# A change to a kernel

A Trainium2 kernel in raw Bass. Each change is traced through the code before it is run; then its result is given, and at the end why.

## The inputs

From the reference program:

~~~python
kernel_name = 'mk_conv_seq_d2_conv_nchw128_r2_345388'
~~~

The reference program's inputs, by name, type and shape:

~~~text
x: float32 [8, 64, 64, 64]
L0_conv_gn_g: float32 [64]
L0_conv_gn_b: float32 [64]
L0_conv_ciw: float32 [64, 64]
L0_conv_cib: float32 [64]
L0_conv_pe: float32 [1000, 64]
L0_conv_ln1g: float32 [64]
L0_conv_ln1b: float32 [64]
L0_conv_wq: float32 [64, 64]
L0_conv_bq: float32 [64]
L0_conv_wk: float32 [64, 64]
L0_conv_bk: float32 [64]
L0_conv_wv: float32 [64, 64]
L0_conv_bv: float32 [64]
L0_conv_win: float32 [192, 64]
L0_conv_bin_: float32 [192]
L0_conv_wout: float32 [64, 64]
L0_conv_bout: float32 [64]
L0_conv_ln2g: float32 [64]
L0_conv_ln2b: float32 [64]
L0_conv_w1: float32 [128, 64]
L0_conv_b1: float32 [128]
L0_conv_w2: float32 [128, 64]
L0_conv_b2: float32 [128]
L0_conv_w3: float32 [64, 128]
L0_conv_b3: float32 [64]
L0_conv_cow: float32 [64, 64]
L0_conv_cob: float32 [64]
L1_conv_w1: float32 [64, 64, 3, 3]
L1_conv_b1: float32 [64]
L1_conv_w2: float32 [64, 64, 3, 3]
L1_conv_b2: float32 [64]
~~~

## The kernel

This version passes the check below. Parts that the changes do not touch are left out, as marked.

~~~python
import concourse.bass as bass
from concourse import mybir
from contextlib import ExitStack
B, C, HW = 8, 64, 64
HEADS = 8
HD = C // HEADS
HID = 2 * C
PIX = HW * HW
TILE = 2 * HW
TILES = PIX // TILE
PAIRS = B // 2
P = 2 * C
SLOTS = HW // 2 + 1
PADW = HW + 2
STEPS = 3
H_STEP = 1.0 / 3.0
TAPS = 3
POOL_I = 3
F32, F32R = mybir.dt.float32, mybir.dt.float32r
ALU, ACT, AX = mybir.AluOpType, mybir.ActivationFunctionType, mybir.AxisListType
K_ID, K_CEN, K_GRP, K_MEAN, K_END = 0, P, 2 * P, 3 * P, 3 * P + 2
def wait(eng, sem, n):
    if isinstance(n, int) and n <= 0:
        return
    eng.wait_ge(sem, n)
def setup_weights(nc, d, s, top):
    with ExitStack() as ctx:
        def sb(name, shape, dt=F32):
            return ctx.enter_context(nc.sbuf_tensor(name, shape, dt))
        def ps(name, shape):
            return ctx.enter_context(nc.psum_tensor(name, shape, F32))
        def sem(name):
            return ctx.enter_context(nc.semaphore(name))
# ... lines 34 to 74 left out
        ident, center = top["consts"][:, K_ID:K_ID + P], top["consts"][:, K_CEN:K_CEN + P]
# ... lines 76 to 99 left out
        at = {}
        block = ctx.enter_context(nc.Block())
        def x_pair(p):
            return d["x"][2 * p:2 * p + 2].rearrange("b c h w -> (b c) (h w)")
# ... lines 104 to 106 left out
            def link(ins, name=None):
                n[0] += 1
                ins.then_inc(dve_done, 1)
                dve.wait_ge(dve_done, n[0])
                if name:
                    at[name] = n[0]
# ... lines 113 to 128 left out
            link(dve.tensor_copy(top["cowT"][:, :], pt[1][:, C:2 * C]))
            for k in range(2):
                link(dve.tensor_copy(cowrep[:, k, :], pt[1][0:C, C:2 * C]), "cowT")
# ... lines 132 to 134 left out
            link(dve.tensor_copy(top["w2T"][:, :], pt[2][:, HID:2 * HID]), "w1raw")
# ... lines 136 to 151 left out
            link(dve.tensor_copy(top["w3T"][:, :], pt[1][:, 0:C]))
            dve.wait_ge(pe_done, 9)
            link(dve.tensor_tensor(top["cols"][:, 4:5], pt[2][:, 0:1], top["cols"][:, 4:5], ALU.add))
            link(dve.tensor_tensor(top["cols"][:, 2:3], pt[2][:, 8:9], top["cols"][:, 2:3], ALU.add))
            link(dve.tensor_scalar(top["cols"][:, 8:9], top["cols"][:, 7:8], H_STEP, None, ALU.mult), "small")
# ... lines 157 to 199 left out
        @block.sync
        def _(sp):
            for k, (dst, src) in enumerate(loads):
                if k % 2 == 0:
                    sp.dma_start(dst, src).then_inc(loaded, 16)
            for p in range(PAIRS):
                if p >= 2:
                    sp.wait_ge(dve_done, at[f"x{p - 2}"])
                sp.dma_start(xst[p % 2][:, :], x_pair(p)).then_inc(xin[p % 2], 16)
            sp.wait_ge(dve_done, at["beta"])
            sp.dma_start(top["wcat"][C:C + 1, :, :], beta[:, :]).then_inc(beta_moved, 16)
            sp.wait_ge(beta_moved, 16)
        @block.scalar
        def _(act):
            for k, (dst, src) in enumerate(loads):
                if k % 2 == 1:
                    act.dma_start(dst, src).then_inc(loaded, 16)
        @block.gpsimd
        def _(pool):
            pool.wait_ge(dve_done, at["gvar"])
            pool.tensor_tensor(ga[:, :], gvar[:, :], gexp[:, :], ALU.pow).then_inc(rs_ready, 1)
        @block.tensor
        def _(pe):
            def need(name):
                pe.wait_ge(dve_done, at[name])
            pe.wait_ge(loaded, all_loaded)
            for t in range(3):
                m = pe.transpose(pt[0][0:C, C * t:C * (t + 1)], win[:, t, :], ident[0:C, 0:C])
            m.then_inc(pe_done, 1)
            pe.transpose(pt[1][:, 0:C], wout2[:, :, :].rearrange("p a b -> p (a b)"), ident[0:C, 0:C])
            pe.transpose(pt[1][0:C, 2 * C:2 * C + B], pen[:, :], ident[0:B, 0:B])
            pe.transpose(pt[1][:, C:2 * C], cow2[:, :, :].rearrange("p a b -> p (a b)"),
                         ident[0:C, 0:C]).then_inc(pe_done, 1)
            pe.transpose(pt[2][:, 0:HID], w1n[:, :, :].rearrange("p a b -> p (a b)"), ident)
            pe.transpose(pt[2][:, HID:2 * HID], w2n[:, :, :].rearrange("p a b -> p (a b)"),
                         ident).then_inc(pe_done, 1)
            need("wiT")
            for t in range(3):
                m = pe.matmul(pt[3][0:C, C * t:C * (t + 1)], wqkv[:, t, :], wiT[:, t, :], start=True, stop=True)
            m.then_inc(pe_done, 1)
            need("rq")
            pe.matmul(pt[4][0:C, 0:3 * C], center[0:C, 0:C], rqg[:, :], start=True, stop=True).then_inc(pe_done, 1)
            pe.matmul(pt[5][:, 0:3 * C], reps[:, 0, :], rq[:, :], start=True, stop=False)
            for t in range(3):
                pe.matmul(pt[5][:, C * t:C * (t + 1)], reps[:, 1 + t, :], wiT[:, t, :], start=False, stop=False)
            pe.matmul(pt[5][:, 0:3 * C], ones1[:, :], binr[:, :], start=False, stop=True).then_inc(pe_done, 1)
            need("basis")
            pe.matmul(pt[0][0:C, 0:4 * C], ciw[:, :], basis[:, :], start=True, stop=True).then_inc(pe_done, 1)
            need("cowT")
            pe.matmul(pt[1][:, 0:C], w3n[:, :], top["cowT"][0:C, :], start=True, stop=True).then_inc(pe_done, 1)
            need("w1raw")
            pe.matmul(pt[2][:, 0:1], cowrep[:, :, :].rearrange("p a b -> p (a b)"), vec[:, B3:B3 + 1],
                      start=True, stop=True)
            pe.matmul(pt[2][:, 8:9], w1raw[0:C, :], vec[:, LN2B:LN2B + 1], start=True, stop=True)\
                .then_inc(pe_done, 1)
            for k in range(2):
                need(f"cw{k}")
                if k:
                    need("cwout0")
                for ky in range(TAPS):
                    for kx in range(TAPS):
                        m = pe.transpose(pt[3 + ky][:, C * kx:C * (kx + 1)],
                                         cw2[:, TAPS * ky + kx, :, :].rearrange("p a b -> p (a b)"), ident[0:C, 0:C])
                m.then_inc(pe_done, 1)
            need("means")
            pe.matmul(pt[6][:, 0:PAIRS], group, means[:, :], start=True, stop=True).then_inc(pe_done, 1)
            need("wvar")
            for k, src in enumerate((means, wvar)):
                for e in range(2):
                    m = pe.matmul(pt[7][0:C, B * k + PAIRS * e:B * k + PAIRS * (e + 1)], group[:, C * e:C * (e + 1)],
                                  src[:, :], start=True, stop=True)
            m.then_inc(pe_done, 1)
            need("gb")
            pe.matmul(pt[0][0:C, 0:B], wall[:, 0:C], gb[:, :], start=True, stop=True).then_inc(pe_done, 1)
            need("cvec")
            pe.matmul(pt[1][0:B, 0:4 * C], cvec[:, :], basis[:, :], start=True, stop=True).then_inc(pe_done, 1)
def attention_block(nc, d, top):
    with ExitStack() as ctx:
        def sb(name, shape, dt=F32):
            return ctx.enter_context(nc.sbuf_tensor(name, shape, dt))
        def ps(name, shape):
            return ctx.enter_context(nc.psum_tensor(name, shape, F32))
        def sem(name):
            return ctx.enter_context(nc.semaphore(name))
        N = PAIRS * TILE
        S = B * B * HEADS
        raw = [sb(f"raw{k}", [P, B, 4 * C]) for k in range(2)]
        qkv = [sb(f"qkv{k}", [P, B, 3 * C]) for k in range(2)]
        xr = [sb(f"xr{k}", [P, B, HW]) for k in range(2)]
        prod1 = sb("prod1", [P, HD, S])
        prod2 = sb("prod2", [P, B, B * C])
# ... lines 291 to 297 left out
        shifted = sb("shifted", [P, S])
        exps = sb("exps", [P, S])
        den = sb("den", [P, C])
        rden = sb("rden", [P, C])
        attn = sb("attn", [P, S])
        z = sb("z", [P, N])
        z1 = sb("z1", [P, N])
        cen2 = sb("cen2", [P, N])
        sq2 = sb("sq2", [P, N])
        tn2 = sb("tn2", [P, N])
        gel = [sb(f"gel{e}", [P, N]) for e in range(2)]
        gated = [sb(f"gated{e}", [P, N]) for e in range(2)]
        q_ps = [ps(f"q_ps{k}", [P, 2, 4 * C]) for k in range(2)]
        b2 = ps("b2", [P, 512])
        b3 = ps("b3", [P, 512])
        b4 = ps("b4", [P, 512])
        b5 = ps("b5", [P, 512])
        b6 = ps("b6", [P, 512])
        b7 = ps("b7", [P, 512])
        xt_in = [sem("xt_in0"), sem("xt_in1")]
        xr_in = [sem("xr_in0"), sem("xr_in1")]
        qkv_mm, scoresT_mm, scores_mm, av_mm = sem("qkv_mm"), sem("scoresT_mm"), sem("scores_mm"), sem("av_mm")
        z1_mm, cen2_mm, g_mm, var2_mm = sem("z1_mm"), sem("cen2_mm"), sem("g_mm"), sem("var2_mm")
        rstd2_mm, a_mm, out_mm = sem("rstd2_mm"), sem("a_mm"), sem("out_mm")
        raw_out, scoresT_out, z_out, z1_out = sem("raw_out"), sem("scoresT_out"), sem("z_out"), sem("z1_out")
        sq2_out, cen2_out, exp_out, gelu_out = sem("sq2_out"), sem("cen2_out"), sem("exp_out"), sem("gelu_out")
        stats_done, tiny_done, smax_done, shift_done = sem("stats_done"), sem("tiny_done"), sem("smax_done"), sem("shift_done")
        den_done, rden_done, qkv_done, p1_dve = sem("den_done"), sem("rden_done"), sem("qkv_done"), sem("p1_dve")
        p2_dve, tn2_done, gated_done, x_done = sem("p2_dve"), sem("tn2_done"), sem("gated_done"), sem("x_done")
        var2_done = sem("var2_done")
        rstd1_done, rstd2_done, attn_done = sem("rstd1_done"), sem("rstd2_done"), sem("attn_done")
        p1_pool, p2_pool = sem("p1_pool"), sem("p2_pool")
        ident, center = top["consts"][:, K_ID:K_ID + P], top["consts"][:, K_CEN:K_CEN + P]
        cmean = top["consts"][:, K_MEAN:K_MEAN + 2]
        cols = top["cols"]
        ND, NP = B - POOL_I, POOL_I
        x_flat = d["x"].rearrange("b c h w -> c b (h w)")
        x_rows = d["x"].rearrange("b c h w -> c b h w")
        xs = top["xs"]
        def p1_product(eng, k, i):
            v = qkv[k]
            q = v[:, i, 0:C].rearrange("p (e h) -> p e h", h=HEADS).unsqueeze(2).broadcast_to([P, HD, B, HEADS])
            kk = v[:, :, C:2 * C].rearrange("p j (e h) -> p e j h", h=HEADS)
            out = prod1[:, :, C * i:C * (i + 1)].rearrange("p e (j h) -> p e j h", h=HEADS)
            return eng.tensor_tensor(out, q, kk, ALU.mult)
        def p2_product(eng, k, j):
            a = attn[:, :].rearrange("p (i j h) -> p j i h", i=B, j=B)[:, j].unsqueeze(3).broadcast_to([P, B, HEADS, HD])
            v = qkv[k][:, j, 2 * C:3 * C].rearrange("p (h e) -> p h e", h=HEADS).unsqueeze(1).broadcast_to([P, B, HEADS, HD])
            out = prod2[:, j, :].rearrange("p (i h e) -> p i h e", i=B, h=HEADS)
            return eng.tensor_tensor(out, a, v, ALU.mult)
        def pe_qkv(pe, t, k, g):
            if g == 0:
                pe.wait_ge(xt_in[k], 16 * ((t - k) // 2 + 1) if isinstance(t, int) else (t - k) * 8 + 16)
            wait(pe, raw_out, 4 * t + g - 1)
            for e in range(2):
                m = pe.matmul(q_ps[g % 2][:, e, :], top["xt"][k][:, 2 * g + e, :], top["wcat"][:, 2 * g + e, :],
                              start=True, stop=True)
            m.then_inc(qkv_mm, 1)
        def pe_scores_t(pe, t):
            wait(pe, p1_dve, ND * (t + 1))
            wait(pe, p1_pool, NP * (t + 1))
            wait(pe, tn2_done, t - 1)
            for blk in range(4):
                for e in range(HD):
                    m = pe.matmul(b2[:, P * blk:P * (blk + 1)], prod1[:, e, P * blk:P * (blk + 1)], ident,
                                  start=(e == 0), stop=(e == HD - 1), is_transpose=True)
            m.then_inc(scoresT_mm, 1)
        def pe_scores(pe, t):
            wait(pe, scoresT_out, t + 1)
            wait(pe, shift_done, t)
            for blk in range(4):
                m = pe.transpose(b3[:, P * blk:P * (blk + 1)], scoresT[:, blk, :], ident)
            m.then_inc(scores_mm, 1)
        def pe_av(pe, t):
            wait(pe, p2_dve, ND * (t + 1))
            wait(pe, p2_pool, NP * (t + 1))
            wait(pe, gated_done, 2 * t - 1)
            for p in range(PAIRS):
                for j in range(B):
                    m = pe.matmul(b4[:, TILE * p:TILE * (p + 1)], prod2[:, j, P * p:P * (p + 1)], ident,
                                  start=(j == 0), stop=(j == B - 1), is_transpose=True)
            m.then_inc(av_mm, 1)
        def pe_z1(pe, t, k):
            wait(pe, z_out, t + 1)
            wait(pe, x_done, 4 * t)
            pe.matmul(b5[:, :], top["woutT"][:, :], z[:, :], start=True, stop=False)
            for p in range(PAIRS):
                m = pe.matmul(b5[:, TILE * p:TILE * (p + 1)], traw[k][:, 2 * p:2 * p + 2, :], ident,
                              start=False, stop=(p == PAIRS - 1), is_transpose=True)
            m.then_inc(z1_mm, 1)
        traw = [sb(f"traw{k}", [P, B, C]) for k in range(2)]
        def pe_center(pe, t):
            wait(pe, z1_out, t + 1)
            pe.matmul(b4[:, :], center, z1[:, :], start=True, stop=True).then_inc(cen2_mm, 1)
        def pe_g(pe, t, e):
            if e == 0:
                wait(pe, gated_done, 2 * t)
            half = slice(C * e, C * e + C)
            pe.matmul((b6, b7)[e][:, :], top["w2T"][half, :], z1[half, :], start=True, stop=True).then_inc(g_mm, 1)
        def pe_var2(pe, t):
            wait(pe, sq2_out, t + 1)
            for p in range(PAIRS):
                m = pe.matmul(b2[:, 2 * p:2 * p + 2], sq2[:, TILE * p:TILE * (p + 1)], cmean, start=True, stop=True)
            m.then_inc(var2_mm, 1)
        def pe_rstd2(pe, t):
            wait(pe, rrep_done, t + 1)
            for p in range(PAIRS):
                m = pe.transpose(b2[:, TILE * p:TILE * (p + 1)],
                                 rrep[:, 2 * p:2 * p + 2, :].rearrange("p a b -> p (a b)"), ident)
            m.then_inc(rstd2_mm, 1)
        rrep = sb("rrep", [P, B, C])
        rrep_done = sem("rrep_done")
        def pe_a(pe, t, e):
            if e == 0:
                wait(pe, tn2_done, t + 1)
            wait(pe, gelu_out, 2 * t + e + 1)
            half = slice(C * e, C * e + C)
            pe.matmul((b4, b6)[e][:, :], top["w1T"][half, :], tn2[half, :], start=True, stop=True).then_inc(a_mm, 1)
        def rows(ap, r):
            return ap.rearrange("p (q r w) -> p r q w", q=PAIRS, r=2)[:, r]
        def pe_cow(pe, t, e):
            half = slice(C * e, C * e + C)
            for r in range(2):
                dst = slice(C * (1 - r), C * (1 - r) + C)
                pe.matmul((b5, b7)[e][dst, 0:PAIRS * HW], top["cowT"][half, :], rows(z1[half, :], r),
                          start=True, stop=False)
        def pe_out(pe, t, e):
            wait(pe, gated_done, 2 * t + e + 1)
            for r in range(2):
                dst = slice(C * (1 - r), C * (1 - r) + C)
                m = pe.matmul((b5, b7)[e][dst, 0:PAIRS * HW], top["w3T"][:, :], rows(gated[e][:, :], r),
                              start=False, stop=True)
            m.then_inc(out_mm, 1)
        def act_raw(act, t, k, g):
            wait(act, qkv_mm, 4 * t + g + 1)
            if g == 0:
                wait(act, z1_mm, t - 1)
                wait(act, qkv_done, B * (t - 1))
            act.activation(traw[k][:, 2 * g:2 * g + 2, :], q_ps[g % 2][:, :, 0:C], ACT.Identity)
            act.activation(raw[k][:, 2 * g:2 * g + 2, C:4 * C], q_ps[g % 2][:, :, C:4 * C], ACT.Identity)\
                .then_inc(raw_out, 1)
        def act_scores_t(act, t):
            wait(act, scoresT_mm, t + 1)
            wait(act, scores_mm, t)
            act.activation(scoresT[:, :, :].rearrange("p a b -> p (a b)"), b2[:, :], ACT.Identity).then_inc(scoresT_out, 1)
        def act_z(act, t):
            wait(act, av_mm, t + 1)
            wait(act, z1_mm, t)
            act.activation(z[:, :], b4[:, :], ACT.Identity).then_inc(z_out, 1)
        def act_z1(act, t):
            wait(act, z1_mm, t + 1)
            act.activation(z1[:, :], b5[:, :], ACT.Identity, bias=cols[:, 1:2]).then_inc(z1_out, 1)
        def act_center(act, t):
            wait(act, cen2_mm, t + 1)
            wait(act, var2_mm, t)
            wait(act, tn2_done, t)
            act.activation(sq2[:, :], b4[:, :], ACT.Square).then_inc(sq2_out, 1)
            act.activation(cen2[:, :], b4[:, :], ACT.Identity).then_inc(cen2_out, 1)
        def act_exp(act, t):
            wait(act, shift_done, t + 1)
            wait(act, attn_done, t)
            wait(act, den_done, t)
            act.activation(exps[:, :], shifted[:, :], ACT.Exp, scale=float(HD) ** -0.5).then_inc(exp_out, 1)
        def act_gelu(act, t, e):
            wait(act, g_mm, 2 * t + e + 1)
            wait(act, gated_done, 2 * t + e - 1)
            act.activation(gel[e][:, :], (b6, b7)[e][:, :], ACT.Gelu, bias=cols[:, 3:4]).then_inc(gelu_out, 1)
        def dve_softmax_max(dve, t):
            wait(dve, scores_mm, t + 1)
            wait(dve, shift_done, t)
            view = b3[:, :].rearrange("p (i j h) -> p i h j", i=B, j=B)
            dve.tensor_reduce(smax[:, :].rearrange("p (i h) -> p i h", i=B), view, AX.X, ALU.max).then_inc(smax_done, 1)
            wait(dve, smax_done, t + 1)
            wait(dve, exp_out, t)
            top_of = smax[:, :].rearrange("p (i h) -> p i h", i=B).unsqueeze(2).broadcast_to([P, B, B, HEADS])
            dve.tensor_tensor(shifted[:, :].rearrange("p (i j h) -> p i j h", i=B, j=B),
                              b3[:, :].rearrange("p (i j h) -> p i j h", i=B, j=B), top_of, ALU.subtract)\
                .then_inc(shift_done, 1)
        def dve_softmax_sum(dve, t):
            wait(dve, exp_out, t + 1)
            wait(dve, rden_done, t)
            dve.tensor_reduce(den[:, :].rearrange("p (i h) -> p i h", i=B),
                              exps[:, :].rearrange("p (i j h) -> p i h j", i=B, j=B), AX.X, ALU.add).then_inc(den_done, 1)
            wait(dve, den_done, t + 1)
            wait(dve, attn_done, t)
            dve.reciprocal(rden[:, :], den[:, :]).then_inc(rden_done, 1)
        def dve_stats(dve, t, k, g):
            wait(dve, raw_out, 4 * t + g + 1)
            if g == 0:
                wait(dve, tiny_done, 5 * t)
            for i in (2 * g, 2 * g + 1):
                dve.bn_stats(st1[:, i, :], traw[k][:, i, :]).then_inc(stats_done, 1)
        def dve_var1(dve, t):
            wait(dve, stats_done, B * (t + 1))
            wait(dve, rstd1_done, t)
            dve.tensor_tensor(tiny[:, 0, :], st1[:, :, 1], st1[:, :, 4], ALU.subtract).then_inc(tiny_done, 1)
            dve.tensor_tensor(tiny[:, 1, :], st1[:, :, 2], st1[:, :, 5], ALU.add).then_inc(tiny_done, 1)
            wait(dve, tiny_done, 5 * t + 2)
            dve.scalar_tensor_tensor(tiny[:, 2, :], tiny[:, 0, :], C / 4.0, tiny[:, 0, :], ALU.mult, ALU.mult)\
                .then_inc(tiny_done, 1)
            wait(dve, tiny_done, 5 * t + 3)
            dve.tensor_tensor(tiny[:, 2, :], tiny[:, 2, :], tiny[:, 1, :], ALU.add).then_inc(tiny_done, 1)
            wait(dve, tiny_done, 5 * t + 4)
            dve.tensor_scalar(tiny[:, 3, :], tiny[:, 2, :], 1.0 / C, 1e-5, ALU.mult, ALU.add).then_inc(tiny_done, 1)
        def dve_qkv(dve, t, k):
            wait(dve, rstd1_done, t + 1)
            wait(dve, p2_pool, NP * (t - 1))
            wait(dve, p2_dve, ND * (t - 1))
            for i in range(B):
                dve.scalar_tensor_tensor(qkv[k][:, i, :], raw[k][:, i, C:4 * C], rstd1[:, i:i + 1], top["brep"][:, :],
                                         ALU.mult, ALU.add).then_inc(qkv_done, 1)
        def dve_p1(dve, t, k):
            wait(dve, qkv_done, B * (t + 1))
            wait(dve, scoresT_mm, t)
            for i in range(ND):
                p1_product(dve, k, i).then_inc(p1_dve, 1)
        def dve_rrep(dve, t):
            wait(dve, rstd2_done, t + 1)
            wait(dve, rstd2_mm, t)
            dve.tensor_scalar(rrep[:, :, :], rstd2[:, :].unsqueeze(2).broadcast_to([P, B, C]), 1.0, None, ALU.mult)\
                .then_inc(rrep_done, 1)
        def dve_p2(dve, t, k, js):
            wait(dve, attn_done, t + 1)
            wait(dve, av_mm, t)
            for j in js:
                p2_product(dve, k, j).then_inc(p2_dve, 1)
        def dve_var2(dve, t):
            wait(dve, var2_mm, t + 1)
            wait(dve, rstd2_done, t)
            dve.tensor_scalar(var2[:, :], b2[:, 0:B], 1e-5, None, ALU.add).then_inc(var2_done, 1)
        def dve_tn2(dve, t):
            wait(dve, rstd2_mm, t + 1)
            wait(dve, cen2_out, t + 1)
            wait(dve, a_mm, 2 * t)
            dve.tensor_tensor(tn2[:, :], b2[:, :], cen2[:, :], ALU.mult).then_inc(tn2_done, 1)
        def dve_gated(dve, t, e):
            wait(dve, a_mm, 2 * t + e + 1)
            wait(dve, gelu_out, 2 * t + e + 1)
            wait(dve, out_mm, 2 * t + e - 1)
            dve.scalar_tensor_tensor(gated[e][:, :], (b4, b6)[e][:, :], cols[:, 2:3], gel[e][:, :], ALU.add, ALU.mult)\
                .then_inc(gated_done, 1)
        def dve_x(dve, t, k):
            if isinstance(t, int):
                dve.wait_ge(xr_in[k], 32 * ((t - k) // 2 + 1))
            else:
                dve.wait_ge(xr_in[k], (t - k) * 16 + 32)
            for e in range(2):
                wait(dve, out_mm, 2 * t + e + 1)
                for r in range(2):
                    half = slice(C * (1 - r), C * (1 - r) + C)
                    dve.scalar_tensor_tensor(
                        xs[half, e::2, bass.ds(t + r, 1), :].rearrange("p q s w -> p q (s w)"),
                        (b5, b7)[e][half, 0:PAIRS * HW].rearrange("p (q w) -> p q w", q=PAIRS),
                        cols[half, 4:5], xr[k][half, e::2, :], ALU.add, ALU.add).then_inc(x_done, 1)
        def pool_rstd1(pool, t):
            wait(pool, tiny_done, 5 * t + 5)
            wait(pool, qkv_done, B * t)
            pool.tensor_tensor(rstd1[:, :], tiny[:, 3, :], top["half"][:, :], ALU.pow).then_inc(rstd1_done, 1)
        def pool_attn(pool, t):
            wait(pool, rden_done, t + 1)
            wait(pool, p2_dve, ND * t)
            wait(pool, p2_pool, NP * t)
            r = rden[:, :].rearrange("p (i h) -> p i h", i=B).unsqueeze(2).broadcast_to([P, B, B, HEADS])
            pool.tensor_tensor(attn[:, :].rearrange("p (i j h) -> p i j h", i=B, j=B),
                               exps[:, :].rearrange("p (i j h) -> p i j h", i=B, j=B), r, ALU.mult).then_inc(attn_done, 1)
        def pool_p2(pool, t, k, js):
            wait(pool, attn_done, t + 1)
            wait(pool, av_mm, t)
            for j in js:
                p2_product(pool, k, j).then_inc(p2_pool, 1)
        def pool_rstd2(pool, t):
            wait(pool, var2_done, t + 1)
            wait(pool, rrep_done, t)
            pool.tensor_tensor(rstd2[:, :], var2[:, :], top["half"][:, :], ALU.pow).then_inc(rstd2_done, 1)
        def pool_p1(pool, t, k):
            wait(pool, qkv_done, B * (t + 1))
            wait(pool, scoresT_mm, t)
            for i in range(ND, B):
                p1_product(pool, k, i).then_inc(p1_pool, 1)
        def sp_xt(sp, t, k):
            wait(sp, qkv_mm, 4 * (t - 1))
            src = x_flat[:, :, bass.ds(t * TILE, TILE)]
            sp.dma_start(top["xt"][k][0:C, :, :], src).then_inc(xt_in[k], 16)
        def sp_xr(sp, t, k):
            wait(sp, x_done, 4 * (t - 1))
            for r in range(2):
                half = slice(C * (1 - r), C * (1 - r) + C)
                sp.dma_start(xr[k][half, :, :],
                             x_rows[:, :, bass.ds(2 * t + r, 1), :].rearrange("c b r w -> c b (r w)")).then_inc(xr_in[k], 16)
        def pe_iteration(pe, t, k, fin, mid, new):
            if fin:
                pe_av(pe, t)
            if mid:
                pe_scores_t(pe, t + 1)
            if fin:
                pe_z1(pe, t, k)
            if mid:
                pe_scores(pe, t + 1)
            if new:
                for g in range(3):
                    pe_qkv(pe, t + 2, k, g)
            if fin:
                pe_center(pe, t)
            if new:
                pe_qkv(pe, t + 2, k, 3)
            if fin:
                pe_g(pe, t, 0)
                pe_var2(pe, t)
                pe_g(pe, t, 1)
                pe_cow(pe, t, 0)
                pe_rstd2(pe, t)
                pe_a(pe, t, 0)
                pe_a(pe, t, 1)
                pe_cow(pe, t, 1)
                pe_out(pe, t, 0)
                pe_out(pe, t, 1)
        def act_iteration(act, t, k, fin, mid, new):
            if fin:
                act_z(act, t)
            if mid:
                act_scores_t(act, t + 1)
            if fin:
                act_z1(act, t)
            if new:
                act_raw(act, t + 2, k, 0)
                act_raw(act, t + 2, k, 1)
            if mid:
                act_exp(act, t + 1)
            if fin:
                act_center(act, t)
            if new:
                act_raw(act, t + 2, k, 2)
                act_raw(act, t + 2, k, 3)
            if fin:
                act_gelu(act, t, 0)
                act_gelu(act, t, 1)
        def dve_iteration(dve, t, k, fin, mid, new):
            if mid:
                dve_softmax_max(dve, t + 1)
            if new:
                dve_stats(dve, t + 2, k, 0)
                dve_stats(dve, t + 2, k, 1)
            if mid:
                dve_softmax_sum(dve, t + 1)
            if new:
                dve_stats(dve, t + 2, k, 2)
                dve_stats(dve, t + 2, k, 3)
                dve_var1(dve, t + 2)
            if fin:
                dve_var2(dve, t)
            if mid:
                dve_p2(dve, t + 1, 1 - k, range(0, 2))
            if fin:
                dve_rrep(dve, t)
            if mid:
                dve_p2(dve, t + 1, 1 - k, range(2, ND))
            if fin:
                dve_tn2(dve, t)
            if new:
                dve_qkv(dve, t + 2, k)
            if fin:
                dve_gated(dve, t, 0)
                dve_gated(dve, t, 1)
            if new:
                dve_p1(dve, t + 2, k)
            if fin:
                dve_x(dve, t, k)
        def pool_iteration(pool, t, k, fin, mid, new):
            if mid:
                pool_attn(pool, t + 1)
            if new:
                pool_rstd1(pool, t + 2)
            if fin:
                pool_rstd2(pool, t)
            if mid:
                pool_p2(pool, t + 1, 1 - k, range(ND, B))
            if new:
                pool_p1(pool, t + 2, k)
        def sp_iteration(sp, t, k, fin, mid, new):
            if new:
                if not isinstance(t, int) or t + 4 < TILES:
                    sp_xt(sp, t + 4, k)
                sp_xr(sp, t + 2, k)
        def run(eng, iteration):
            for t in range(-2, 2):
                iteration(eng, t, t % 2, t >= 0, t >= -1, True)
            with eng.Fori(1, TILES // 2 - 2) as pair:
                for k in range(2):
                    iteration(eng, pair * 2 + k, k, True, True, True)
            for t in range(TILES - 4, TILES):
                iteration(eng, t, t % 2, True, t + 1 < TILES, t + 2 < TILES)
        block = ctx.enter_context(nc.Block())
        @block.tensor
        def _(pe):
            run(pe, pe_iteration)
        @block.scalar
        def _(act):
            run(act, act_iteration)
        @block.vector
        def _(dve):
            run(dve, dve_iteration)
        @block.gpsimd
        def _(pool):
            run(pool, pool_iteration)
        @block.sync
        def _(sp):
            sp_xt(sp, 0, 0)
            sp_xt(sp, 1, 1)
            run(sp, sp_iteration)
def conv_steps(nc, d, top):
    with ExitStack() as ctx:
        def sb(name, shape, dt=F32):
            return ctx.enter_context(nc.sbuf_tensor(name, shape, dt))
        def sem(name):
            return ctx.enter_context(nc.semaphore(name))
        xs, cols = top["xs"], top["cols"]
        a_hi, a_lo = (sb(n, [P, SLOTS, PADW], F32R) for n in ("a_hi", "a_lo"))
        m_hi, m_lo = (sb(n, [P, SLOTS + 1, PADW], F32R) for n in ("m_hi", "m_lo"))
        RING = 3
        evac = [sb(f"evac{k}", [P, 8, HW]) for k in range(RING)]
        result = sb("result", [P, SLOTS, HW])
        banks = [ctx.enter_context(nc.psum_tensor(f"conv{k}", [P, 8, HW], F32)) for k in range(8)]
        zeroed, conv_mm, evac_out, split_x, split_m = sem("zeroed"), sem("conv_mm"), sem("evac_out"), sem("split_x"), sem("split_m")
        x_added, hi_done, result_done, stored = sem("x_added"), sem("hi_done"), sem("result_done"), sem("stored")
        QA = [(8 * q, 8) for q in range(4)] + [(SLOTS - 1, 1)]
        QM = [(8 * q, 8) for q in range(4)]
        PER_STEP = len(QA) + len(QM)
        PER_IMAGE = STEPS * PER_STEP
        tiles = [(s, c, q) for s in range(STEPS) for c in range(2) for q in range(len((QM, QA)[c]))]
        NA, NM = len(QA), len(QM)
        def bank_free(n):
            before = [k for k in range(n) if k % 8 == n % 8]
            return before[-1] + 1 if before else [k for k in range(PER_IMAGE) if k % 8 == n % 8][-1] + 1 - PER_IMAGE
        def pe_image(pe, img, first):
            for n, (s, c, q) in enumerate(tiles):
                base = img * PER_IMAGE
                need = bank_free(n)
                if not (first and need <= 0):
                    pe.wait_ge(evac_out, base + need)
                if c == 0:
# ... lines 738 to 751 left out
                m.then_inc(conv_mm, 1)
        def act_image(act, img, first):
            for n, (s, c, q) in enumerate(tiles):
                act.wait_ge(conv_mm, img * PER_IMAGE + n + 1)
                s0, cnt = (QM, QA)[c][q]
                if not (first and n < RING):
                    act.wait_ge(*freed(img, n))
                if c == 0:
                    act.activation(evac[n % RING][:, 0:cnt, :], banks[n % 8][:, 0:cnt, :], ACT.Relu,
                                   bias=cols[:, 6:7]).then_inc(evac_out, 1)
                else:
                    act.activation(evac[n % RING][:, 0:cnt, :], banks[n % 8][:, 0:cnt, :], ACT.Identity,
                                   bias=cols[:, 8:9], scale=H_STEP).then_inc(evac_out, 1)
        def freed(img, n):
            k = n - RING
            back = 0 if k >= 0 else 1
            s, c, q = tiles[k % PER_IMAGE]
            if c == 0:
                return split_m, (img * (NM * STEPS)) + (NM * s + q + 1 - back * NM * STEPS)
            return x_added, (img * (XA * STEPS)) + (XA * s + adds(q + 1) - back * XA * STEPS)
        XA = NA + 1
        def adds(q):
            return q + 1 if q else 0
        def split(dve, src, hi, lo, img, count, what):
            dve.tensor_scalar(hi, src, 1.0, None, ALU.mult).then_inc(hi_done, 1)
            dve.wait_ge(hi_done, count)
            dve.tensor_tensor(lo, src, hi.bitcast(F32), ALU.subtract).then_inc(what, 1)
        HI = (NA + NM) * STEPS
        def x_of(img, s0, cnt):
            return xs[:, bass.ds(img, 1), s0:s0 + cnt, :].rearrange("p b s w -> p (b s) w")
        def first_split(dve, img, n0):
            for q, (s0, cnt) in enumerate(QA):
                split(dve, x_of(img, s0, cnt), a_hi[:, s0:s0 + cnt, 1:1 + HW], a_lo[:, s0:s0 + cnt, 1:1 + HW],
                      img, img * HI + (n0 + q + 1), split_x)
        def dve_image(dve, img, last):
            h = NA
            x_adds = 0
            for n, (s, c, q) in enumerate(tiles):
# ... lines 790 to 804 left out
                for part, p0, pc in parts:
                    x_adds += 1
                    xv = xs[part, bass.ds(img, 1), p0:p0 + pc, :].rearrange("p b s w -> p (b s) w")
                    dve.tensor_tensor(xv, xv, evac[n % RING][part, p0 - s0:p0 - s0 + pc, :], ALU.add).then_inc(x_added, 1)
                dve.wait_ge(x_added, img * (XA * STEPS) + x_adds)
                if s < STEPS - 1:
# ... lines 811 to 819 left out
        STORED = 16 * 2 * NM
        def sp_image(sp, img):
            for q in range(NM):
                sp.wait_ge(result_done, img * NA + q + 2)
                s0 = 8 * q
                sp.dma_start(out[bass.ds(img, 1), 0, :, s0:s0 + 8, :].rearrange("b c p w -> (b c) p w"),
                             result[C:P, s0:s0 + 8, :]).then_inc(stored, 16)
                sp.dma_start(out[bass.ds(img, 1), 1, :, s0:s0 + 8, :].rearrange("b c p w -> (b c) p w"),
                             result[0:C, s0 + 1:s0 + 9, :]).then_inc(stored, 16)
        block = ctx.enter_context(nc.Block())
        @block.tensor
        def _(pe):
            pe.wait_ge(zeroed, 6)
            pe_image(pe, 0, True)
            with pe.Fori(1, B) as img:
                pe_image(pe, img, False)
        @block.scalar
        def _(act):
            act_image(act, 0, True)
            with act.Fori(1, B) as img:
                act_image(act, img, False)
        @block.vector
        def _(dve):
            for t in (a_hi, a_lo, m_hi, m_lo):
                dve.memset(t[:, :, :].bitcast(F32), 0.0).then_inc(zeroed, 1)
            dve.memset(xs[0:C, :, 0, :], 0.0).then_inc(zeroed, 1)
            dve.memset(xs[C:P, :, SLOTS - 1, :], 0.0).then_inc(zeroed, 1)
            dve.wait_ge(zeroed, 6)
            first_split(dve, 0, 0)
            dve_image(dve, 0, False)
            with dve.Fori(1, B - 1) as img:
                dve_image(dve, img, False)
            dve_image(dve, B - 1, True)
        @block.sync
        def _(sp):
            with sp.Fori(0, B) as img:
                sp_image(sp, img)
            sp.wait_ge(stored, STORED * B)
def program(nc, d):
    with ExitStack() as ctx:
        def sb(name, shape, dt=F32):
            return ctx.enter_context(nc.sbuf_tensor(name, shape, dt))
        top = {
            "consts": sb("consts", [P, K_END]),
            "cols": sb("cols", [P, 9]),
            "half": sb("half", [P, B]),
            "xt": [sb(f"xt{k}", [C + 1, B, TILE]) for k in range(2)],
            "wcat": sb("wcat", [C + 1, B, 4 * C]),
# ... lines 868 to 872 left out
            "xs": sb("xs", [P, B, SLOTS, HW]),
# ... lines 874 to 877 left out
_INS = ["x"] + ["L0_conv_" + n for n in (
    "gn_g gn_b ciw cib pe ln1g ln1b wq bq wk bk wv bv win bin_ wout bout ln2g ln2b w1 b1 w2 b2 w3 b3 cow cob").split()] \
    + ["L1_conv_" + n for n in "w1 b1 w2 b2".split()]
def kernel(**inputs):
# ... lines 882 to 888 left out
        half = slice(C * k, C * k + C)
# ... lines 890 to 895 left out
    for name in _INS:
        a = np.ascontiguousarray(inputs[name])
        arrays[f"in_{name}"] = a
        d[name] = nc.dram_tensor(f"in_{name}", a.shape, mb.dt.from_np(a.dtype), kind="ExternalInput").ap()
    arrays["in_consts"] = consts
    d["consts"] = nc.dram_tensor("in_consts", consts.shape, mb.dt.float32, kind="ExternalInput").ap()
    d["out"] = nc.dram_tensor("out_y", (B, C, HW, HW), mb.dt.float32, kind="ExternalOutput").ap()
# ... lines 903 to 906 left out
~~~

## The check

Each version is built for the chip and then run in the instruction-level simulator with its race detector on. The run must end, and the outputs must be finite and agree with the reference within bounds. A version can fail by a data race, a semaphore race, a deadlock, NaN or inf, wrong values, a read of memory that it has not written, or a refusal by the build. The simulator fills memory that was never written with NaN and refuses most reads of bytes that still belong to an earlier tile.

## Change 1, to the kernel above

~~~diff
--- before.py
+++ after.py
@@ -301,7 +301,7 @@
         rden = sb("rden", [P, C])
         attn = sb("attn", [P, S])
         z = sb("z", [P, N])
-        z1 = sb("z1", [P, N])
+        z1 = [sb(f"z1_{k}", [P, N]) for k in range(2)]
         cen2 = sb("cen2", [P, N])
         sq2 = sb("sq2", [P, N])
         tn2 = sb("tn2", [P, N])
@@ -334,6 +334,8 @@
         x_flat = d["x"].rearrange("b c h w -> c b (h w)")
         x_rows = d["x"].rearrange("b c h w -> c b h w")
         xs = top["xs"]
+        def upto(n):
+            return min(n, TILES) if isinstance(n, int) else n
         def p1_product(eng, k, i):
             v = qkv[k]
             q = v[:, i, 0:C].rearrange("p (e h) -> p e h", h=HEADS).unsqueeze(2).broadcast_to([P, HD, B, HEADS])
@@ -365,13 +367,14 @@
         def pe_scores(pe, t):
             wait(pe, scoresT_out, t + 1)
             wait(pe, shift_done, t)
+            wait(pe, gelu_out, 2 * (t - 1))
             for blk in range(4):
                 m = pe.transpose(b3[:, P * blk:P * (blk + 1)], scoresT[:, blk, :], ident)
             m.then_inc(scores_mm, 1)
         def pe_av(pe, t):
             wait(pe, p2_dve, ND * (t + 1))
             wait(pe, p2_pool, NP * (t + 1))
-            wait(pe, gated_done, 2 * t - 1)
+            wait(pe, gated_done, 2 * t - 3)
             for p in range(PAIRS):
                 for j in range(B):
                     m = pe.matmul(b4[:, TILE * p:TILE * (p + 1)], prod2[:, j, P * p:P * (p + 1)], ident,
@@ -379,28 +382,32 @@
             m.then_inc(av_mm, 1)
         def pe_z1(pe, t, k):
             wait(pe, z_out, t + 1)
-            wait(pe, x_done, 4 * t)
+            wait(pe, x_done, 4 * (t - 1))
             pe.matmul(b5[:, :], top["woutT"][:, :], z[:, :], start=True, stop=False)
             for p in range(PAIRS):
                 m = pe.matmul(b5[:, TILE * p:TILE * (p + 1)], traw[k][:, 2 * p:2 * p + 2, :], ident,
                               start=False, stop=(p == PAIRS - 1), is_transpose=True)
             m.then_inc(z1_mm, 1)
         traw = [sb(f"traw{k}", [P, B, C]) for k in range(2)]
-        def pe_center(pe, t):
+        def pe_center(pe, t, k):
             wait(pe, z1_out, t + 1)
-            pe.matmul(b4[:, :], center, z1[:, :], start=True, stop=True).then_inc(cen2_mm, 1)
-        def pe_g(pe, t, e):
+            pe.matmul(b4[:, :], center, z1[k][:, :], start=True, stop=True).then_inc(cen2_mm, 1)
+        def pe_g(pe, t, k, e):
             if e == 0:
                 wait(pe, gated_done, 2 * t)
+            else:
+                wait(pe, shift_done, upto(t + 2))
             half = slice(C * e, C * e + C)
-            pe.matmul((b6, b7)[e][:, :], top["w2T"][half, :], z1[half, :], start=True, stop=True).then_inc(g_mm, 1)
+            pe.matmul((b6, b3)[e][:, :], top["w2T"][half, :], z1[k][half, :], start=True, stop=True).then_inc(g_mm, 1)
         def pe_var2(pe, t):
             wait(pe, sq2_out, t + 1)
+            wait(pe, tn2_done, t)
             for p in range(PAIRS):
                 m = pe.matmul(b2[:, 2 * p:2 * p + 2], sq2[:, TILE * p:TILE * (p + 1)], cmean, start=True, stop=True)
             m.then_inc(var2_mm, 1)
         def pe_rstd2(pe, t):
             wait(pe, rrep_done, t + 1)
+            wait(pe, var2_done, t + 1)
             for p in range(PAIRS):
                 m = pe.transpose(b2[:, TILE * p:TILE * (p + 1)],
                                  rrep[:, 2 * p:2 * p + 2, :].rearrange("p a b -> p (a b)"), ident)
@@ -410,23 +417,24 @@
         def pe_a(pe, t, e):
             if e == 0:
                 wait(pe, tn2_done, t + 1)
-            wait(pe, gelu_out, 2 * t + e + 1)
+                wait(pe, cen2_out, upto(t + 2))
+            else:
+                wait(pe, gelu_out, 2 * t + 1)
+                wait(pe, x_done, 4 * t)
             half = slice(C * e, C * e + C)
             pe.matmul((b4, b6)[e][:, :], top["w1T"][half, :], tn2[half, :], start=True, stop=True).then_inc(a_mm, 1)
         def rows(ap, r):
             return ap.rearrange("p (q r w) -> p r q w", q=PAIRS, r=2)[:, r]
-        def pe_cow(pe, t, e):
+        def out_of(e, r):
+            return (b5, b7)[e][C * (1 - r):C * (1 - r) + C, 0:PAIRS * HW]
+        def pe_cow(pe, t, k, e):
             half = slice(C * e, C * e + C)
             for r in range(2):
-                dst = slice(C * (1 - r), C * (1 - r) + C)
-                pe.matmul((b5, b7)[e][dst, 0:PAIRS * HW], top["cowT"][half, :], rows(z1[half, :], r),
-                          start=True, stop=False)
+                pe.matmul(out_of(e, r), top["cowT"][half, :], rows(z1[k][half, :], r), start=True, stop=False)
         def pe_out(pe, t, e):
             wait(pe, gated_done, 2 * t + e + 1)
             for r in range(2):
-                dst = slice(C * (1 - r), C * (1 - r) + C)
-                m = pe.matmul((b5, b7)[e][dst, 0:PAIRS * HW], top["w3T"][:, :], rows(gated[e][:, :], r),
-                              start=False, stop=True)
+                m = pe.matmul(out_of(e, r), top["w3T"][:, :], rows(gated[e][:, :], r), start=False, stop=True)
             m.then_inc(out_mm, 1)
         def act_raw(act, t, k, g):
             wait(act, qkv_mm, 4 * t + g + 1)
@@ -444,9 +452,9 @@
             wait(act, av_mm, t + 1)
             wait(act, z1_mm, t)
             act.activation(z[:, :], b4[:, :], ACT.Identity).then_inc(z_out, 1)
-        def act_z1(act, t):
+        def act_z1(act, t, k):
             wait(act, z1_mm, t + 1)
-            act.activation(z1[:, :], b5[:, :], ACT.Identity, bias=cols[:, 1:2]).then_inc(z1_out, 1)
+            act.activation(z1[k][:, :], b5[:, :], ACT.Identity, bias=cols[:, 1:2]).then_inc(z1_out, 1)
         def act_center(act, t):
             wait(act, cen2_mm, t + 1)
             wait(act, var2_mm, t)
@@ -461,7 +469,7 @@
         def act_gelu(act, t, e):
             wait(act, g_mm, 2 * t + e + 1)
             wait(act, gated_done, 2 * t + e - 1)
-            act.activation(gel[e][:, :], (b6, b7)[e][:, :], ACT.Gelu, bias=cols[:, 3:4]).then_inc(gelu_out, 1)
+            act.activation(gel[e][:, :], (b6, b3)[e][:, :], ACT.Gelu, bias=cols[:, 3:4]).then_inc(gelu_out, 1)
         def dve_softmax_max(dve, t):
             wait(dve, scores_mm, t + 1)
             wait(dve, shift_done, t)
@@ -506,10 +514,10 @@
             for i in range(B):
                 dve.scalar_tensor_tensor(qkv[k][:, i, :], raw[k][:, i, C:4 * C], rstd1[:, i:i + 1], top["brep"][:, :],
                                          ALU.mult, ALU.add).then_inc(qkv_done, 1)
-        def dve_p1(dve, t, k):
+        def dve_p1(dve, t, k, images):
             wait(dve, qkv_done, B * (t + 1))
             wait(dve, scoresT_mm, t)
-            for i in range(ND):
+            for i in images:
                 p1_product(dve, k, i).then_inc(p1_dve, 1)
         def dve_rrep(dve, t):
             wait(dve, rstd2_done, t + 1)
@@ -547,8 +555,8 @@
                     half = slice(C * (1 - r), C * (1 - r) + C)
                     dve.scalar_tensor_tensor(
                         xs[half, e::2, bass.ds(t + r, 1), :].rearrange("p q s w -> p q (s w)"),
-                        (b5, b7)[e][half, 0:PAIRS * HW].rearrange("p (q w) -> p q w", q=PAIRS),
-                        cols[half, 4:5], xr[k][half, e::2, :], ALU.add, ALU.add).then_inc(x_done, 1)
+                        out_of(e, r).rearrange("p (q w) -> p q w", q=PAIRS), cols[half, 4:5], xr[k][half, e::2, :],
+                        ALU.add, ALU.add).then_inc(x_done, 1)
         def pool_rstd1(pool, t):
             wait(pool, tiny_done, 5 * t + 5)
             wait(pool, qkv_done, B * t)
@@ -584,54 +592,66 @@
                 half = slice(C * (1 - r), C * (1 - r) + C)
                 sp.dma_start(xr[k][half, :, :],
                              x_rows[:, :, bass.ds(2 * t + r, 1), :].rearrange("c b r w -> c b (r w)")).then_inc(xr_in[k], 16)
-        def pe_iteration(pe, t, k, fin, mid, new):
-            if fin:
+        def pe_iteration(pe, t, k, new, mid, cur, old):
+            if cur:
                 pe_av(pe, t)
+            if old:
+                pe_rstd2(pe, t - 1)
+            if cur:
+                pe_z1(pe, t, k)
             if mid:
                 pe_scores_t(pe, t + 1)
-            if fin:
-                pe_z1(pe, t, k)
+            if new:
+                pe_qkv(pe, t + 2, k, 0)
             if mid:
                 pe_scores(pe, t + 1)
             if new:
-                for g in range(3):
-                    pe_qkv(pe, t + 2, k, g)
-            if fin:
-                pe_center(pe, t)
+                pe_qkv(pe, t + 2, k, 1)
+                pe_qkv(pe, t + 2, k, 2)
+            if cur:
+                pe_center(pe, t, k)
             if new:
                 pe_qkv(pe, t + 2, k, 3)
-            if fin:
-                pe_g(pe, t, 0)
+            if old:
+                pe_a(pe, t - 1, 0)
+                pe_a(pe, t - 1, 1)
+                pe_cow(pe, t - 1, 1 - k, 0)
+                pe_cow(pe, t - 1, 1 - k, 1)
+                pe_out(pe, t - 1, 0)
+                pe_out(pe, t - 1, 1)
+            if cur:
+                pe_g(pe, t, k, 0)
                 pe_var2(pe, t)
-                pe_g(pe, t, 1)
-                pe_cow(pe, t, 0)
-                pe_rstd2(pe, t)
-                pe_a(pe, t, 0)
-                pe_a(pe, t, 1)
-                pe_cow(pe, t, 1)
-                pe_out(pe, t, 0)
-                pe_out(pe, t, 1)
-        def act_iteration(act, t, k, fin, mid, new):
-            if fin:
+                pe_g(pe, t, k, 1)
+        def act_iteration(act, t, k, new, mid, cur, old):
+            if cur:
                 act_z(act, t)
+                act_z1(act, t, k)
             if mid:
                 act_scores_t(act, t + 1)
-            if fin:
-                act_z1(act, t)
             if new:
                 act_raw(act, t + 2, k, 0)
+            if mid:
+                act_exp(act, t + 1)
+            if new:
                 act_raw(act, t + 2, k, 1)
-            if mid:
-                act_exp(act, t + 1)
-            if fin:
+                act_raw(act, t + 2, k, 2)
+            if cur:
                 act_center(act, t)
             if new:
-                act_raw(act, t + 2, k, 2)
                 act_raw(act, t + 2, k, 3)
-            if fin:
+            if cur:
                 act_gelu(act, t, 0)
                 act_gelu(act, t, 1)
-        def dve_iteration(dve, t, k, fin, mid, new):
+        def dve_iteration(dve, t, k, new, mid, cur, old):
+            if mid:
+                dve_p1(dve, t + 1, 1 - k, range(0, 2))
+            if old:
+                dve_rrep(dve, t - 1)
+            if mid:
+                dve_p1(dve, t + 1, 1 - k, range(2, ND))
+            if old:
+                dve_tn2(dve, t - 1)
             if mid:
                 dve_softmax_max(dve, t + 1)
             if new:
@@ -643,49 +663,49 @@
                 dve_stats(dve, t + 2, k, 2)
                 dve_stats(dve, t + 2, k, 3)
                 dve_var1(dve, t + 2)
-            if fin:
-                dve_var2(dve, t)
             if mid:
                 dve_p2(dve, t + 1, 1 - k, range(0, 2))
-            if fin:
-                dve_rrep(dve, t)
-            if mid:
-                dve_p2(dve, t + 1, 1 - k, range(2, ND))
-            if fin:
-                dve_tn2(dve, t)
+            if old:
+                dve_gated(dve, t - 1, 0)
+            if mid:
+                dve_p2(dve, t + 1, 1 - k, range(2, 4))
+            if old:
+                dve_gated(dve, t - 1, 1)
+            if mid:
+                dve_p2(dve, t + 1, 1 - k, range(4, ND))
             if new:
                 dve_qkv(dve, t + 2, k)
-            if fin:
-                dve_gated(dve, t, 0)
-                dve_gated(dve, t, 1)
-            if new:
-                dve_p1(dve, t + 2, k)
-            if fin:
-                dve_x(dve, t, k)
-        def pool_iteration(pool, t, k, fin, mid, new):
-            if mid:
+            if old:
+                dve_x(dve, t - 1, 1 - k)
+            if cur:
+                dve_var2(dve, t)
+        def pool_iteration(pool, t, k, new, mid, cur, old):
+            if old:
+                pool_rstd2(pool, t - 1)
+            if mid:
+                pool_p1(pool, t + 1, 1 - k)
                 pool_attn(pool, t + 1)
             if new:
                 pool_rstd1(pool, t + 2)
-            if fin:
-                pool_rstd2(pool, t)
             if mid:
                 pool_p2(pool, t + 1, 1 - k, range(ND, B))
-            if new:
-                pool_p1(pool, t + 2, k)
-        def sp_iteration(sp, t, k, fin, mid, new):
-            if new:
-                if not isinstance(t, int) or t + 4 < TILES:
-                    sp_xt(sp, t + 4, k)
-                sp_xr(sp, t + 2, k)
+        def sp_iteration(sp, t, k, new, mid, cur, old):
+            if not isinstance(t, int) or t + 4 < TILES:
+                sp_xt(sp, t + 4, k)
+            if mid:
+                sp_xr(sp, t + 1, 1 - k)
         def run(eng, iteration):
-            for t in range(-2, 2):
-                iteration(eng, t, t % 2, t >= 0, t >= -1, True)
-            with eng.Fori(1, TILES // 2 - 2) as pair:
+            def peeled(t):
+                exists = [0 <= u < TILES for u in (t + 2, t + 1, t, t - 1)]
+                iteration(eng, t, t % 2, *exists)
+            first, last = 4, TILES - 4
+            for t in range(-2, first):
+                peeled(t)
+            with eng.Fori(first // 2, last // 2) as pair:
                 for k in range(2):
-                    iteration(eng, pair * 2 + k, k, True, True, True)
-            for t in range(TILES - 4, TILES):
-                iteration(eng, t, t % 2, True, t + 1 < TILES, t + 2 < TILES)
+                    iteration(eng, pair * 2 + k, k, True, True, True, True)
+            for t in range(last, TILES + 1):
+                peeled(t)
         block = ctx.enter_context(nc.Block())
         @block.tensor
         def _(pe):
~~~

### Trace

1. The diff in order.
 - `z1` becomes two [P,512] F32 buffers: 2 KiB more per partition.
 - `upto` clamps Python integers to 32.
 - `pe_scores` gains a `gelu_out` wait (bank b3). `pe_av` relaxes to `2*t-3` (b4). `pe_z1` relaxes to `4*(t-1)` (b5).
 - `pe_center`, `pe_g`, `pe_cow` and `act_z1` take `k`. The e=1 gelu moves from b7 to b3.
 - `pe_var2` and `pe_rstd2` gain waits (b2). `pe_a` has new waits (b4, b6). `out_of` names the old slices of b5 and b7.
 - `dve_p1` takes `images`.
 - All five iterations are reordered, with the tail of tile t-1 now in iteration t. `sp_xr` moves one tile, and `run` peels t=-2..3 and 28..32.

2. Loop coverage. TILES=32, first=4, last=28. `Fori(2, 14)` gives pair 2..13, so t=4..27. With the peeled -2..3 and 28..32, the flags give new tiles 0..31 at t=-2..29, mid at -1..30, cur at 0..31 and old at 1..32. In Python -1%2=1, so `1 - k` is tile 0's slot at t=-1; at t=32, k=0 and `1 - k`=1 fits tile 31. Every tile gets every stage once.

3. Do the symbolic thresholds stay right? `upto` leaves an expression alone, and its largest is 29, under 32. At the tail, `pe_g(31,…,1)` asks shift_done 32 and `pe_a(31,0)` asks cen2_out 32; both totals are 32. For `dve_x(t-1, 1-k)` with k=0, t'-k' is 2·pair-2, so the wait is 32·pair, the two 16s for each of pair loads. Reachable and exact.

4. Bank b2. The PE order is rstd2(t-1), scoresT(t+1), var2(t).
 - rstd2(t-1) waits `var2_done` t, so the DVE read of var2(t-1) is over.
 - scoresT(t+1) waits `tn2_done` t, so tn2(t-1) has read rstd2.
 - var2(t) follows `pe_scores(t+1)`, which waited scoresT_out t+2, so ACT has read the transposes.
 - At t=31 there is no mid, and the added `wait(pe, tn2_done, t)` covers var2(31) against tn2(30).

5. Bank b3, now shared by scores and gelu. Can g(t,1) overwrite scores(t+1) too soon? It waits shift_done t+2, which counts tile t+1's subtract, the last reader after the max. Can scores(t+2) overwrite g(t,1)? `wait(pe, gelu_out, 2 * (t - 1))` with index t+2 asks 2t+2, both gelus of tile t. At t=0: scores(1) needs gelu_out 0, g(0,1) needs shift_done 2, scores(2) needs gelu_out 2. Both directions hold.

6. Bank b4. Sequence av(t), center(t), a(t-1,0), av(t+1).
 - center waits z1_out t+1, which follows z1, which follows ACT's read into z.
 - a(t-1,0) waits cen2_out t+1; ACT runs Square then Identity, and its queue is FIFO per the Trainium skill's PSUM page, so both reads precede.
 - av(t+1) waits gated_done 2(t+1)-3=2t-1. Tiles 0..t-2 give 2t-2 and gated(t-1,0) is one more. For t+1=2 this asks 1, which is gated(0,0). The relaxed number is exact.

7. Banks b5, b6 and b7.
 - z1(t) waits x_done 4(t-1), so x(t-2) has read b5. cow(t-1,0) follows center(t), which waited z1_out t+1. At t=32, center(31) had already waited z1_out 32.
 - For b7, a(t-1,1) precedes both cows and waits x_done 4(t-1), covering x(t-2).
 - For b6, a(t-1,1) waits gelu_out 2t-1, so gelu(t-1,0) has read; g(t,0) waits gated_done 2t, so gated(t-1,1) has read.
 - Accumulation: cow(e) starts each half of bank b5 or b7, and out(e) adds without start. Nothing else enters that bank between: the bank's quadrants in the two halves are distinct, so the second start does not clear the first half's bits.

8. `z1[k]`: `act_z1(t)` overwrites the buffer read by center, g and cow of tile t-2. cow(t-2) runs in PE iteration t-1, before z1(t). `act_z1` waits z1_mm t+1, and matmuls complete in program order per the TensorE page, so all those reads have ended. `pe_cow(t-1, 1-k)` reads `z1[1-k]`, written by `act_z1(t-1)`. First use is tile 0 in buffer 0.

9. Other SBUF reuse.
 - cen2 waits tn2_done t; sq2 waits var2_mm t.
 - gated[0] of tile t-1 waits out_mm 2t-3, which is out(t-2,0). gel[e] waits gated(t-1,e).
 - rrep waits rstd2_mm t-1; pool's rstd2 waits rrep_done t-1.
 - prod1 for tile t+1 waits scoresT_mm t+1 on DVE and pool alike, and the split images 0..1 and 2..4 still give ND=5.
 - qkv(t+2) waits p2 of tile t on both engines, and each engine issues p1(t) before p2(t). The Pool p2 increment means all cores finished; p1 was earlier on each core, and scoresT(t), which led to p2(t), had itself waited p1_pool.
 - xr(t+1) waits x_done 4t, so x(t-1) has read that slot; the DVE wait had consumed the earlier increments.

10. Is there a cycle in iteration t? Walk it.
 - DVE: p1(t+1) needs qkv(t+1) and scoresT(t), both older. rrep(t-1) needs pool rstd2(t-1), first on pool, which needs var2(t-1), last on DVE earlier.
 - PE: av(t) needs p2(t) and gated(t-2,0), older; rstd2(t-1) needs rrep. Then tn2(t-1) frees scoresT(t+1), with pool's p1 right after rstd2.
 - ACT: z, z1, scores_t(t+1), raw 0, exp(t+1). exp needs shift(t+1), which needs scores(t+1), issued before qkv 1; that needs only scores_t and gelu(t-1).
 - PE qkv 2 needs raw 0; center(t) needs z1; qkv 3 needs raw 1. ACT raw 3 follows center. a(t-1,0) needs cen2(t) and tn2(t-1).
 - DVE then passes stats 2, 3 and var1, p2, gated(t-1,0) and gated(t-1,1), freeing out(t-1,0) and out(t-1,1). qkv(t+2) uses pool rstd1, which follows attn(t+1), already fed by softmax_sum. x(t-1) follows out.
 - PE g(t,0) needs gated_done 2t; var2(t) needs sq2; then DVE var2(t) closes. No engine waits on something behind its own place.

11. Edges. At t=-2 only tile 0 loads run, with nonpositive waits skipped. At t=0 there is no old; var2(0) is consumed by pool at t=1. SP at t=1 waits x_done 4, met by x(0) in DVE's t=1. xt(t+4) waits qkv_mm 4(t+3), from PE's t, and was issued two iterations ahead of use. At t=32 rrep, tn2, a, gated, out and x of tile 31 finish.

12. Legality and space. Pool touches only SBUF; DVE reads one PSUM tensor in each changed call; new `out_of` slices equal the old ones. All callers pass the new arguments. The 2 KiB growth is small, and the left-out program lines prevent a total. No semaphore is added. The left-out dve_image and pe_image lines lie in an unchanged stage.

13. Weighing: the riskiest new access is g(t,1) and scores sharing b3, closed by `wait(pe, shift_done, upto(t + 2))` one way and `wait(pe, gelu_out, 2 * (t - 1))` the other. The relaxed b4 count also matches its reader exactly, and the relaxed b5 count covers its readers. The arithmetic per tile is unchanged, so the forecast is a pass.

Verdict before the run: it passes the check (chance of passing: 90 in 100).

### Result

The version passed the check.

## Why change 1 passed

A near version failed with a data race:

~~~text
PsumBankConflict: PSUM bank conflict (core 0): PE WRITE(b5) and the earlier PE WRITE(b5) both use PSUM bank 5, partitions 64-95, and nothing orders them: the earlier instruction is PE instruction #275 and engine PE is only synchronized with PE instructions through #273. PSUM collision: two Tensor Engine matmuls from different row tiles (stationary operands at SBUF partitions 0 and 64, tiling mode 64x64) write the same PSUM bank quadrant (partitions 64-127 and 64-127) without ordering. The PE array runs different row tiles of one tiling mode concurrently; on trn2 this is NRT error 1004 (PSUM_COLLISION) at 4 or more fp32 columns per matmul and silently wrong sums at 1-2 columns.
[cut]
~~~

From that version to this one (the hunks that bear on the fault; 7 others are left out):

~~~diff
--- before.py
+++ after.py
@@ -394,7 +397,7 @@
                 wait(pe, gated_done, 2 * t)
             else:
-                wait(pe, gelu_out, 2 * t)
+                wait(pe, shift_done, upto(t + 2))
             half = slice(C * e, C * e + C)
-            pe.matmul((b6, b7)[e][:, :], top["w2T"][half, :], z1[k][half, :], start=True, stop=True).then_inc(g_mm, 1)
+            pe.matmul((b6, b3)[e][:, :], top["w2T"][half, :], z1[k][half, :], start=True, stop=True).then_inc(g_mm, 1)
         def pe_var2(pe, t):
             wait(pe, sq2_out, t + 1)
@@ -423,6 +427,5 @@
             return ap.rearrange("p (q r w) -> p r q w", q=PAIRS, r=2)[:, r]
         def out_of(e, r):
-            half = slice(C * (1 - r), C * (1 - r) + C)
-            return b5[half, :].rearrange("p (q e w) -> p e q w", q=PAIRS, e=2)[:, e]
+            return (b5, b7)[e][C * (1 - r):C * (1 - r) + C, 0:PAIRS * HW]
         def pe_cow(pe, t, k, e):
             half = slice(C * e, C * e + C)
@@ -467,5 +470,5 @@
             wait(act, g_mm, 2 * t + e + 1)
             wait(act, gated_done, 2 * t + e - 1)
-            act.activation(gel[e][:, :], (b6, b7)[e][:, :], ACT.Gelu, bias=cols[:, 3:4]).then_inc(gelu_out, 1)
+            act.activation(gel[e][:, :], (b6, b3)[e][:, :], ACT.Gelu, bias=cols[:, 3:4]).then_inc(gelu_out, 1)
         def dve_softmax_max(dve, t):
             wait(dve, scores_mm, t + 1)
~~~

The rule is on the Trainium skill's PSUM page: different row tiles may not write one bank × quadrant at the same time, and software must keep them apart. Disjoint columns do not help. `pe_cow` takes its stationary operand from `top["cowT"][half, :]`, which starts at partition 0 for e=0 and at 64 for e=1.

In the near version `out_of` sliced b5 for both values of e, interleaving their columns. The message names b5, stationary operands at 0 and 64, mode 64x64 and partitions 64-127. Only the two `pe_cow` calls fit that, and r=0 gives that destination, so the pair is likely cow(e=0, r=0) and cow(e=1, r=0). PE queue order did not count as ordering for the checker.

In the passing version `return (b5, b7)[e][C * (1 - r):C * (1 - r) + C, 0:PAIRS * HW]` gives each row tile its own bank. The base kernel used the same pair of banks. b7 is free for this because the e=1 gelu moved to b3, in both `pe_g` and `act_gelu`.

Bank b6 also takes both row tiles, from `pe_g` e=0 and `pe_a` e=1. There `wait(pe, gelu_out, 2 * t + 1)` orders one direction and `wait(pe, gated_done, 2 * t)` the other. The chip was not run.

The trace in hindsight. The forecast was right. Steps 4 to 8 decided it with bank and buffer counts that recount correctly, including gated_done 2t-1 for b4. None asks whether two row tiles meet in one bank; step 7 puts cow in b5 and b7 but argues only accumulation bits and readers.

Step 1 mislabels the waits in `pe_a`: the new ones are `cen2_out` for b4 and `x_done`, which guards b7 as step 7 says, while the `gelu_out` wait for b6 is an old one, loosened from 2t+2 to 2t+1 at e=1. Step 10 is false at "needs only scores_t and gelu(t-1)": `pe_scores(t+1)` also waits shift_done t+1, met an iteration earlier. Step 11 is false at "At t=-2 only tile 0 loads run": SP requests xt for tile 2 there, and tile 0's qkv and statistics also run.

The pass settles the doubt about a cycle under the simulator. The space question in step 12 rested on left-out lines; the build accepted it.

To carry over. When matmul outputs are packed into one PSUM bank, check the start partition of each stationary operand: row tiles at 0 and 64 of one tiling mode need different banks or bank quadrants, or a wait or an explicit drain between them, even when their columns are disjoint.
